# A change to a kernel

A Trainium2 kernel in raw Bass. Each change is traced through the code before it is run; then its result is given, and at the end why.

## The inputs

From the reference program:

~~~python
kernel_name = 'mk_adj_preln_d4_adj_r2_5a9217'
~~~

The reference program's inputs, by name, type and shape:

~~~text
x: float32 [2048, 128]
adj: float32 [2048, 2048]
L0_gnn_weight: float32 [128, 128]
L0_gnn_att_weight: float32 [4, 64]
L2_gnn_W: float32 [3, 128, 128]
L3_gnn_W: float32 [128, 128]
L3_gnn_a: float32 [1, 256]
~~~

## The kernel

This version passes the check below. Parts that the changes do not touch are left out, as marked.

~~~python
import math
import concourse.bass as bass
from concourse import mybir
from contextlib import ExitStack
F32 = mybir.dt.float32
F32R = mybir.dt.float32r
I32 = mybir.dt.int32
BF16 = mybir.dt.bfloat16
ALU = mybir.AluOpType
ACT = mybir.ActivationFunctionType
AX_X = mybir.AxisListType.X
P = 128
N = 2048
T = N // P
D = 128
H = 4
F = D // H
F1 = F + 1
HALF = N // 2
HT = T // 2
GT = 4
NG = T // GT
BANK = 512
PW = 3 * D + 2
PC = 3 * D + 1
WC = H * F1 + H
WP = D + 2 * H
PG = -(-T // 3)
CHUNKS = ((0, 6), (6, 13), (13, 16))
# ... lines 30 to 35 stand in the diff
TINY = 1.2e-38
KB = 1024
LOW = 1.25
def gnn_stack(nc, x, adj, w0, att0, w2, w3, a3, out):
    ctx = ExitStack()
    with ctx:
        def at(name, kb, shape, dt=F32):
            return nc.alloc_sbuf_tensor_at(name, shape, dt, offset=int((kb + LOW) * KB))
        def sem(name):
            return ctx.enter_context(nc.semaphore(name))
        A = at("A", 0, [P, T, N], BF16)
        ATr = at("ATr", 0, [P, T, HALF], F32R)
        AT = at("AT", 64, [P, T, N], BF16)
        X = at("X", 128, [P, T, D])
        WX = at("WX", 136, [P, T, WC])
        WH = WX[:, :, 0:H * F1].rearrange("p t (h f) -> p t h f", f=F1)
        B = 144.5
# ... lines 53 to 89 left out
        accs = [at(f"accs_{b}", B + 15.375 + 6.03125 * b, [P, GT, PC]) for b in range(2)]
        pcs2 = at("pcs2", 171.9375, [P, T, 2 * D], F32R)
        pcs = at("pcs", 187.9375, [P, T, PW], BF16)
        h1 = at("h1", B, [P, T, D])
        h2 = [at(f"h2_{b}", 200 + 2 * b, [P, GT, D]) for b in range(2)]
        Ar = [at(f"Ar_{b}", 8 * b, [P, T, P], F32R) for b in range(4)]
        pcs1 = at("pcs1", 32, [P, T, 2 * D], F32R)
# ... lines 97 to 99 left out
        hTs = [at(f"hTs_{b}", B + 64 + 2 * b, [P, BANK]) for b in range(2)]
# ... lines 101 to 106 left out
        zb = [at(f"zb_{b}", 168 + 4 * b, [P, HT, P]) for b in range(2)]
# ... lines 108 to 119 left out
        accs3 = [at(f"accs3_{b}", 152 + 6.03125 * b, [P, GT, PC]) for b in range(2)]
        pcs3 = at("pcs3", 176, [P, T, 2 * D], F32R)
# ... lines 122 to 191 left out
        bank = [ctx.enter_context(nc.psum_tensor(f"bank{i}", [P, BANK], F32)) for i in range(8)]
# ... lines 193 to 199 left out
        h_ready = sem("h_ready")
# ... lines 201 to 275 left out
        pieces_ready = sem("pieces_ready")
        ar_even = sem("ar_even")
        ar_odd = sem("ar_odd")
        mm_bank = sem("mm_bank")
        mm_copied = sem("mm_copied")
        shift_ready = sem("shift_ready")
        h1_ready = sem("h1_ready")
        acc_used = sem("acc_used")
# ... lines 284 to 306 left out
        CREDIT = {uv_free: 2, p_free: 2, oT_ready: 4, o_turned: 2, o_kept: 2, at_copied[0]: 2, at_copied[1]: 2, mm_copied: 2,
                  some_ready: 2, gathered: 2, w_copied: 2, e_copied: 2, pc_ready: 4,
                  g3_used: 2, e3_copied: 2, num3_bank: 8, acc_used: 2, t_ready: 4, att3_ready: 8, att3_used: 8, un3_kept: 2,
# ... lines 310 to 312 left out
        def choose(engine, layer, by_slots, over_all):
            first = layer == 0
            engine.wait_ge(choice, 2 if first else 3)
            flag = engine.alloc_register(f"dense_{layer}_" + str(engine.engine).split(".")[-1])
            engine.reg_load(flag, (dense if first else dense3)[0:1, 0:1])
# ... lines 318 to 321 left out
        def sweep(engine, tile_step):
            for it in range(2):
                tile_step(it, it)
            with engine.Fori(1, HT - 1) as g:
# ... lines 326 to 331 left out
        def rounds(engine, lead, follow):
# ... lines 333 to 336 left out
            with engine.Fori(0, T // 4 - 1) as g:
# ... lines 338 to 343 left out
        def steps(engine, lead, follow, turn=None):
            lead(0, 0, 0)
            for half in range(2):
                s0 = T * half
                with engine.Fori(0, HT - 1) as g:
                    for b in range(2):
                        lead(s0 + 2 * g + b + 1, 2 * g + b + 1, (b + 1) % 2)
                        follow(s0 + 2 * g + b, 2 * g + b, b, half)
                lead(s0 + T - 1, T - 1, 1)
                follow(s0 + T - 2, T - 2, 0, half)
                if half == 0:
                    if turn is not None:
                        turn()
                    lead(T, 0, 0)
                follow(s0 + T - 1, T - 1, 1, half)
        block = ctx.enter_context(nc.Block())
        @block.sync
        def _(sp):
            sp.dma_start(X[:, :, :], x.rearrange("(t p) f -> p t f", p=P)).then_inc(x_loaded, 16)
            def load(it, b):
                sp.dma_start(a32[b][:, :], adj[bass.ds(it * P, P), :]).then_inc(a_loaded[b], 16)
            for b in range(4):
                load(b, b)
            with sp.Fori(1, NG) as g:
# ... lines 368 to 373 left out
            def by_slots():
# ... lines 375 to 383 left out
                for b in range(2):
                    sp.wait_ge(g_kept[b], 16 * HT)
                    sp.wait_ge(a_kept[b], 16 * HT)
# ... lines 387 to 390 left out
                sp.wait_ge(acc_used, 2 * NG + 2)
# ... lines 392 to 427 left out
        def _(pool):
# ... lines 429 to 441 left out
            def rstd_of(layer):
                for q in range(NG):
                    ts = slice(GT * q, GT * q + GT)
                    pool.wait_ge(var_ready, NG * layer + q + 1)
                    nc.gpsimd.tensor_tensor(rstd[:, ts], var[:, ts], power[:, ts], ALU.pow).then_inc(rstd_ready, 1)
            def diagonal(dst, col, n):
# ... lines 448 to 451 left out
                nc.gpsimd.tensor_tensor(dst[:, :].rearrange("p (t q) -> p t q", q=P),
                                        ident[:, :].unsqueeze(1).to_broadcast([P, 4, P]),
                                        col.unsqueeze(2).to_broadcast([P, 4, P]), ALU.mult).then_inc(diag_ready, 1)
            rstd_of(0)
# ... lines 456 to 460 left out
            for q in range(4):
# ... lines 462 to 468 left out
                for k, (dst, x0, x1) in enumerate((
# ... lines 470 to 473 left out
                    if x1 is None:
                        step = nc.gpsimd.tensor_copy(dst, x0)
                    else:
                        step = nc.gpsimd.tensor_tensor(dst, x0, x1, ALU.subtract)
# ... lines 478 to 480 left out
            def over_all():
# ... lines 482 to 485 left out
                with pool.Fori(0, 2) as g:
                    for e in range(2):
                        h = 2 * g + e
                        pool.wait_ge(oT_ready, 4 * g + 2 * e + 2)
                        nc.gpsimd.tensor_copy(whc[e][:, :, :], WH[:, :, bass.ds(h, 1), :].rearrange("p t o f -> p t (o f)")).then_inc(cur_ready, 1)
                        nc.gpsimd.tensor_copy(cc[e][:, :], c1col[:, bass.ds(h, 1), :].rearrange("p o t -> p (o t)")).then_inc(cur_ready, 1)
                        nc.gpsimd.tensor_copy(cc2[e][:, :], c2col[:, bass.ds(h, 1), :].rearrange("p o t -> p (o t)")).then_inc(cur_ready, 1)
                        for half in range(2):
                            for k in range(4):
                                col = (pmcol, p2col)[k // 2]
                                t0 = HT * half + 4 * (k % 2)
                                diagonal(diag[k % 2], col[:, bass.ds(h, 1), t0:t0 + 4].rearrange("p o t -> p (o t)"),
                                         16 + 16 * g + 8 * e + 4 * half + k)
                pool.wait_ge(bc_bank, 48)
            def by_slots():
                for b in range(4):
                    nc.gpsimd.memset(zc[b][0:HP, NC - 1, :, :], 0.0).then_inc(zc_zero, 1)
                pool.sem_inc(diag_ready, 48)
                pool.wait_ge(zc_zero, 4)
            choose(pool, 0, by_slots, over_all)
            def rstd_group(layer, q):
                ts = slice(GT * q, GT * q + GT)
                pool.wait_ge(var_ready, NG * layer + q + 1)
                nc.gpsimd.tensor_tensor(rstd[:, ts], var[:, ts], power[:, ts], ALU.pow).then_inc(rstd_ready, 1)
            def even_tile(t, done):
# ... lines 511 to 523 stand in the diff
            rstd_group(3, NG - 1)
            for q in range(NG):
                t_diagonal(q)
            def over_all3():
                n0 = 52
                pool.wait_ge(logits_ready, 2)
                for b in range(2):
                    pool.wait_ge(g3_loaded[b], 16)
                    pool.wait_ge(a3_loaded[b], 16)
                pool.wait_ge(qt_ready, NG)
                pool.wait_ge(bc_bank, n0)
                pool.wait_ge(bc_copied, n0)
                for k in range(8):
                    diagonal(diag3[k % 2], (c3, r3)[k // 4][:, 4 * (k % 4):4 * (k % 4) + 4], n0 + k)
                pool.wait_ge(bc_bank, n0 + 8)
                pool.wait_ge(bc_copied, n0 + 8)
                def z_step(jt, s=None):
                    for q in range(2):
                        if s is not None:
# ... lines 543 to 545 left out
                        nc.gpsimd.tensor_tensor(zb[q][:, :, :],
                                                cB3[:, bass.ds(jt * P, P)].unsqueeze(1).to_broadcast([P, HT, P]),
                                                r3[:, HT * q:HT * q + HT].unsqueeze(2).to_broadcast([P, HT, P]),
                                                ALU.add).then_inc(z_ready, 1)
                def lo_step(s, jt, b):
                    for q in range(2):
                        pool.wait_ge(den_ready, 2 * s + q + 1)
                        qs = slice(HT * q, HT * q + HT)
# ... lines 554 to 560 left out
                def att_step(s, jt, b, half):
# ... lines 562 to 570 left out
            for t in range(0, T, 2):
                even_tile(t, 3 * T + max(0, t - 3))
        @block.scalar
        def _(act):
# ... lines 575 to 581 left out
            def convert(it):
                act.wait_ge(a_loaded[it % 4], 16 * (it // 4) + 16)
                nc.scalar.copy(A[:, it, :], a32[it % 4][:, :]).then_inc(a_ready, 1)
            def second_half(it):
                act.wait_ge(at_bank[1], it + 1)
                nc.scalar.copy(AT[:, HT:T, P * it:P * it + P],
                               bankb[2 * (it % 2) + 1][:, :].rearrange("p (j i) -> p j i", j=HT)).then_inc(at_copied[1], 1)
            def turned(q):
                act.wait_ge(hT_banks, q + 1)
                nc.scalar.copy(hT0[:, q * BANK:(q + 1) * BANK], bank[4 + q % 2][:, :]).then_inc(hT_ready, 1)
            convert(0)
            convert(1)
            turned(0)
            turned(1)
            convert(2)
            turned(2)
            turned(3)
# ... lines 599 to 611 left out
            def over_all():
                act.wait_ge(tau_stored, 16)
                for n in range(16):
                    act.wait_ge(bc_bank, n + 1)
                    nc.scalar.copy(cB[n // 4][:, (n % 4) * BANK:(n % 4 + 1) * BANK], bank[4 + n % 2][:, :]).then_inc(bc_copied, 1)
                with act.Fori(0, 2) as g:
                    for e in range(2):
                        for half in range(2):
                            u = 4 * g + 2 * e + half
                            for k in range(4):
                                n = 16 + 4 * u + k
                                lo = HALF * half + BANK * (k % 2)
                                act.wait_ge(bc_bank, n + 1)
                                nc.scalar.copy((pmB, p2B)[k // 2][:, lo:lo + BANK], bank[4 + k % 2][:, :]).then_inc(bc_copied, 1)
                            act.wait_ge(bc_copied, 16 + 4 * u + 4)
                            act.wait_ge(cur_ready, 6 * g + 3 * e + 3)
                            hs = slice(HALF * half, HALF * half + HALF)
# ... lines 629 to 634 left out
                            nc.scalar.copy(oT[half][:, 0:BANK], bank[2 * half][0:F1, :])
                            nc.scalar.copy(oT[half][:, BANK:HALF], bank[2 * half + 1][0:F1, :]).then_inc(oT_ready, 1)
# ... lines 637 to 644 left out
            def slot_copies(it, b):
                act.wait_ge(gathered, it + 3)
                act.wait_ge(pc_used, it + 1)
                nc.scalar.copy(wc[b][:, :, :].rearrange("p c w -> p (c w)"), bank[b % 2][:, 0:NC * WC]).then_inc(w_copied, 1)
# ... lines 649 to 651 left out
                nc.scalar.copy(ATc[b % 2][:, :, :].rearrange("p c i -> p (c i)"),
                               bank[2 + b % 2][:, 0:NC * P]).then_inc(e_copied, 1)
            def copy_output(it):
                act.wait_ge(pc_used, it + 5)
                if not isinstance(it, int):
                    apart(act)
                nc.scalar.copy(Oc[:, bass.ds(it, 1), :, :].rearrange("p o h f -> p (o h f)"),
                               bank[7][:, 0:H * F1]).then_inc(oc_copied, 1)
            def previous_output(it, b):
                if isinstance(it, int) and it == T - 1:
                    for k in range(2):
                        act.wait_ge(g_kept[k], 16 * HT)
                    for q in range(NG - 1):
                        relu(q)
                if not isinstance(it, int) or it > 0:
                    copy_output(it - 1)
            def by_slots():
                rounds(act, slot_copies, previous_output)
                copy_output(T - 1)
                for b in range(2):
# ... lines 672 to 705 stand in the diff
                        turned(q - 1)
                    if turned is not None and q >= 2:
                        projected(q - 2)
                if turned is not None:
                    projected(NG - 2)
                    turned(NG - 1)
                    projected(NG - 1)
            def turned_group(dst, use):
                def run(q):
                    act.wait_ge(hT_banks, 4 * use + q + 1)
                    if q >= 2:
                        act.wait_ge(proj_banks, GT * (q - 1) if use == 1 else T + 2 * q - 2)
                    nc.scalar.copy(dst[q % 2][:, :], bank[2 + q % 2][:, :]).then_inc(hT_ready, 1)
                return run
            def projected2(q):
                for t in range(GT * q, GT * q + GT):
                    act.wait_ge(proj_banks, t + 1)
                    nc.scalar.copy(ys[:, t, :], bank[4 + t % 4][:, 0:3 * D]).then_inc(proj_ready, 1)
            def projected3(q):
                act.wait_ge(proj_banks, T + 2 * q + 1)
                nc.scalar.copy(XW[:, GT * q:GT * q + 3, :].rearrange("p t f -> p (t f)"), bank[4][:, 0:3 * (D + 2)])
                nc.scalar.copy(XW[:, GT * q + 3, :], bank[7][:, 0:D + 2]).then_inc(proj_ready, 1)
                act.wait_ge(proj_ready, T + q + 1)
                ts = slice(GT * q, GT * q + GT)
                nc.scalar.activation(q3[:, ts].unsqueeze(2), XW[:, ts, D:D + 1], ACT.Exp, scale=0.99).then_inc(q3_ready, 1)
                act.wait_ge(proj_banks, T + 2 * q + 2)
                js = slice(q * BANK, q * BANK + BANK)
                half, k = HP * (q % 2), BANK * (q // 2)
# ... lines 734 to 740 stand in the diff
            for q in range(NG):
                act.wait_ge(bc_bank, 48 + q + 1)
                nc.scalar.copy(tB3[:, q * BANK:q * BANK + BANK], bank[6 - 4 * (q % 2)][:, :]).then_inc(bc_copied, 1)
            def broadcast_copies(n0):
                act.wait_ge(bc_copied, n0)
                for k in range(8):
                    act.wait_ge(bc_bank, n0 + k + 1)
                    nc.scalar.copy((cB3, rB3)[k // 4][:, (k % 4) * BANK:(k % 4 + 1) * BANK], bank[4 + k % 2][:, :]).then_inc(bc_copied, 1)
                act.wait_ge(bc_copied, n0 + 8)
            def over_all3():
                for b in range(2):
                    act.wait_ge(g3_loaded[b], 16)
                    act.wait_ge(a3_loaded[b], 16)
                broadcast_copies(52)
                def den_step(s, jt, b):
                    act.wait_ge(num_bank, 2 * s + 2)
                    for q in range(2):
# ... lines 758 to 761 left out
                        nc.scalar.copy(den_hi[b][:, HT * q:HT * q + HT, :], z).then_inc(den_ready, 1)
                def dT_step(s, jt, b, half):
                    for c in range(2):
                        act.wait_ge(att_ready, 2 * s + c + 1)
                        apart(act)
                        lo = HALF * half + BANK * c
                        nc.scalar.activation(dT[c][:, :], rB3[:, lo:lo + BANK], ACT.Exp, bias=c3[:, bass.ds(jt, 1)])
                        nc.scalar.activation(dv[c][:, :], rB3[:, lo:lo + BANK], ACT.Exp, bias=c3s[:, bass.ds(jt, 1)],
                                             scale=0.01).then_inc(dT_ready, 1)
                    act.wait_ge(att_free, s + 1)
                    nc.scalar.copy(xwc[b][:, :], XW[:, bass.ds(jt, 1), 0:D].rearrange("p o f -> p (o f)")).then_inc(xw_cur, 1)
                steps(act, den_step, dT_step)
                for q in range(4):
                    act.wait_ge(u_bank, q + 1)
                    nc.scalar.copy(uT[:, q * BANK:(q + 1) * BANK], bank[4 + q][:, :]).then_inc(uT_ready, 1)
                for q in range(4):
                    act.wait_ge(u_turned, q + 1)
                    nc.scalar.copy(Un[:, 4 * q:4 * q + 4, :].rearrange("p t f -> p (t f)"), bank[q][:, :]).then_inc(un_ready, 1)
# ... lines 780 to 786 left out
            def keep3(it, b):
# ... lines 788 to 790 left out
                nc.scalar.activation(Un[:, bass.ds(it, 1), :].rearrange("p o f -> p (o f)"), bank[6 + b][:, 0:D], ACT.Copy,
                                     scale=um3[:, bass.ds(it, 1)]).then_inc(un3_kept, 1)
# ... lines 793 to 805 left out
        def _(pe):
# ... lines 807 to 812 left out
            def turn_tile(it):
                pe.wait_ge(a_ready, it + 1)
                for grp in range(2):
                    pe.wait_ge(at_copied[grp], it + 1)
                    for k in range(HT):
                        jt = HT * grp + k
                        last = nc.tensor.transpose(bankb[2 * (it % 2) + grp][:, P * k:P * k + P],
                                                   A[:, it, P * jt:P * jt + P], identb[:, :])
                    last.then_inc(at_bank[grp], 1)
                pe.wait_ge(some_ready, it + 1)
                for jt in range(T):
                    last = nc.tensor.matmul(bank[6 + it % 2][:, jt:jt + 1], A[:, it, P * jt:P * jt + P], onesb[:, 0:1],
                                            start=True, stop=True)
                last.then_inc(edge_bank, 1)
            def turn_h(q):
                pe.wait_ge(h_ready, q + 1)
# ... lines 829 to 886 left out
            for first, end in CHUNKS:
                for jt in range(first, end - 1):
                    nc.tensor.matmul(ranks[:, :, jt + 1:end], onesb[:, :],
                                     some[:, :, jt:jt + 1].to_broadcast([P, T, end - 1 - jt]), start=False, stop=False)
# ... lines 891 to 897 left out
            def over_all():
                for n in range(16):
                    broadcast(diag, n, n % 2)
                with pe.Fori(0, 2) as g:
                    for e in range(2):
                        for half in range(2):
                            u = 4 * g + 2 * e + half
# ... lines 905 to 908 left out
                            for jt in range(T):
                                pe.wait_ge(p_ready, T * u + jt + 1)
                                for c in range(2):
                                    last = nc.tensor.matmul(bank[2 * half + c][0:F1, :], whc[e][:, jt, :],
# ... lines 913 to 917 left out
                            for t in range(HT):
                                last = nc.tensor.matmul(bank[6 + half][:, F1 * t:F1 * t + F1], oT[half][:, P * t:P * t + P],
                                                        ident[0:F1, 0:F1], start=True, stop=True)
                            last.then_inc(o_turned, 1)
            def gather(it, b):
# ... lines 923 to 925 left out
                for c, (first, end) in enumerate(CHUNKS):
                    for jt in range(first, end):
                        for k in range(3):
                            nc.tensor.matmul(bank[b % 2][:, WC * c:WC * c + WC], G[b % 2][:, jt, :], whp[:, jt, k, :],
                                             start=jt == first and k == 0, stop=jt == end - 1 and k == 2)
                        last = nc.tensor.matmul(bank[2 + b % 2][:, P * c:P * c + P], G[b % 2][:, jt, :],
                                                AT[:, jt, bass.ds(it * P, P)], start=jt == first, stop=jt == end - 1)
                last.then_inc(gathered, 1)
            def prepare(it, b):
                if not isinstance(it, int) or it < T - 1:
                    gather(it + 1, (b + 1) % 4)
            def slot_output(it, b):
                pe.wait_ge(pc_ready, it + 5)
                pe.wait_ge(w_copied, it + 3)
                if not isinstance(it, int) or it > 0:
                    pe.wait_ge(oc_copied, it)
                for h in range(H):
                    for c in range(NC):
                        last = nc.tensor.matmul(bank[7][:, F1 * h:F1 * h + F1], zc[b][:, c, h, :],
                                                wc[b][:, c, F1 * h:F1 * h + F1], start=c == 0, stop=c == NC - 1)
                last.then_inc(pc_used, 1)
            def by_slots():
                pe.wait_ge(pieces0_ready, 25)
                pe.wait_ge(zc_zero, 4)
                gather(0, 0)
# ... lines 951 to 990 stand in the diff
                    project(NG - 1)
            def turn_group(layer, use):
                def run(q):
                    pe.wait_ge(h_ready, NG * layer + q + 1)
                    if q >= 2:
                        pe.wait_ge(hT_ready, 4 * use + q - 1)
                    for k in range(GT):
                        last = nc.tensor.transpose(bank[2 + q % 2][:, P * k:P * k + P], (h2, h3)[use - 1][q % 2][:, k, :], ident[:, :])
                    last.then_inc(hT_banks, 1)
                return run
            def project2(q):
                pe.wait_ge(hT_ready, 4 + q + 1)
                for t in range(GT * q, GT * q + GT):
                    if t >= 4:
                        pe.wait_ge(proj_ready, t - 3)
                    k = t % GT
                    nc.tensor.matmul(bank[4 + t % 4][:, 0:3 * D], hTs[q % 2][:, P * k:P * k + P],
                                     W2[:, :, :].rearrange("p k o -> p (k o)"), start=True, stop=True).then_inc(proj_banks, 1)
            def project3(q):
                pe.wait_ge(hT_ready, 8 + q + 1)
                pe.wait_ge(proj_ready, T + q)
                for k in range(GT):
                    last = nc.tensor.matmul(bank[4 + 3 * (k // 3)][:, (D + 2) * (k % 3):(D + 2) * (k % 3) + D + 2],
                                            hTs3[q % 2][:, P * k:P * k + P], W3[:, :], start=True, stop=True)
# ... lines 1015 to 1025 stand in the diff
            def t_row(q):
                pe.wait_ge(diag_ready, 48 + q + 1)
                if q >= 2:
                    pe.wait_ge(bc_copied, 48 + q - 1)
                nc.tensor.matmul(bank[6 - 4 * (q % 2)][:, :], ones[:, :], diag3[q % 2][:, :], start=True,
                                 stop=True).then_inc(bc_bank, 1)
            t_row(0)
            t_row(1)
            pe.wait_ge(qt_ready, NG)
            def over_all3():
                t_row(2)
                t_row(3)
                pe.wait_ge(bc_copied, 52)
                for k in range(8):
                    broadcast(diag3, 52 + k, k % 2)
                pe.wait_ge(bc_copied, 60)
                for c in range(4):
                    last = nc.tensor.matmul(bank[4 + c][:, :], zeros[:, :], zeros[:, 0:1].to_broadcast([P, BANK]),
                                            start=True, stop=False)
                def num_step(s, jt, b):
                    pe.wait_ge(lo_ready, 2 * s + 2)
                    pe.wait_ge(num_free, 2 * s + 2)
                    for kt in range(T):
                        if isinstance(s, int) and s % T == 0:
                            pe.wait_ge(atr_ready, s + kt + 1)
                        for part, den in enumerate((den_hi, den_lo)):
                            for c in range(2):
                                last = nc.tensor.matmul(bank[2 * b + c][:, :], den[b][:, kt, :],
                                                        ATr[:, kt, BANK * c:BANK * c + BANK],
                                                        start=kt == 0 and part == 0, stop=kt == T - 1 and part == 1)
                                if kt == T - 1 and part == 1:
                                    last.then_inc(num_bank, 1)
                def u_step(s, jt, b, half):
                    pe.wait_ge(xw_cur, s + 1)
                    for c in range(2):
                        pe.wait_ge(att_ready, 2 * s + c + 3)
                        last = nc.tensor.matmul(bank[4 + 2 * half + c][:, :], xwc[b][:, :], mx[c][:, :], start=False,
# ... lines 1063 to 1075 left out
            def gather3(it, b):
                pe.wait_ge(g3_loaded[b], 8 * (it - b) + 16)
                pe.wait_ge(e3_copied, it + 1)
                for c, (first, end) in enumerate(CHUNKS):
                    for jt in range(first, end):
                        last = nc.tensor.matmul(bank[4 + b][:, 6 * c:6 * c + 6], G3[b][:, jt, :],
                                                rp[:, jt, :, :].rearrange("p w k -> p (w k)"),
                                                start=jt == first, stop=jt == end - 1)
                last.then_inc(g3_used, 1)
            def num3(it, b, p):
                pe.wait_ge(a3_loaded[b], 8 * (it - b) + 16)
                for part in range(NC - 1):
                    pe.wait_ge(denc_ready, 3 * it + part + 1)
                    for c in (2 * p, 2 * p + 1):
                        pe.wait_ge(t_ready, 4 * it + c + 1)
                        for k in range(4):
                            j0 = P * (4 * c + k)
                            nc.tensor.matmul(bank[c][:, P * k:P * k + P], denc[b][:, part, j0:j0 + P],
                                             ATc3[b][:, part, :], start=k == 0 and part == 0, stop=False,
                                             skip_group_check=True)
                pe.wait_ge(denc_ready, 3 * it + 3)
                for k in range(4):
                    j0 = BANK * p + P * k
                    for c in (2 * p, 2 * p + 1):
                        rows = slice(HP * (c % 2), HP * (c % 2) + HP)
                        last = nc.tensor.matmul(bank[c][:, P * k:P * k + P], denw[b][rows, j0:j0 + P],
                                                ATc3[b][rows, NC - 1, :], start=False, stop=k == 3, skip_group_check=True)
# ... lines 1103 to 1111 left out
                last.then_inc(att3_used, 1)
            def tile3(it, b):
                for p in range(2):
                    num3(it, b, p)
                    if within(it, -1):
                        u3(it - 1, 1 - b, 2 * p)
                        u3(it - 1, 1 - b, 2 * p + 1)
                if within(it, 2):
                    gather3(it + 2, b)
            def by_slots3():
                pe.wait_ge(rp_ready, 8)
                gather3(0, 0)
                t_row(2)
                gather3(1, 1)
                t_row(3)
                pe.wait_ge(bc_copied, 52)
                sweep(pe, tile3)
# ... lines 1129 to 1135 stand in the diff
            def then(instruction):
                done[0] += 1
                instruction.then_inc(vec, 1)
                dve.wait_ge(vec, done[0])
            def counted(by_slots, over_all):
                before, after = done[0], []
                def run(part):
                    done[0] = before
                    part()
                    after.append(done[0])
                    if done[0] < after[0]:
                        dve.sem_inc(vec, after[0] - done[0])
                    done[0] = after[0]
                return lambda: run(by_slots), lambda: run(over_all)
            def group(q):
                return slice(GT * q, GT * q + GT)
            def moments(q):
# ... lines 1153 to 1160 left out
            def normal(layer, q, dst):
                dve.wait_ge(rstd_ready, NG * layer + q + 1)
                for t in range(GT * q, GT * q + GT):
                    last = nc.vector.tensor_scalar(dst[:, t, :], X[:, t, :], mv[:, t, 0:1], rstd[:, t:t + 1],
                                                   ALU.subtract, ALU.mult)
                then(last)
                then(nc.vector.tensor_scalar(dst[:, group(q), :], dst[:, group(q), :], 0.0, None, ALU.max))
                dve.sem_inc(h_ready, 1)
            def split(src, dst, q, tmp):
                d = dst[:, group(q), :]
# ... lines 1171 to 1174 left out
                dve.sem_inc(pieces_ready, 1)
            def split_wide(src, dst, q):
                hi = dst[:, group(q), 0:D]
                then(nc.vector.tensor_copy(hi, src))
                then(nc.vector.tensor_tensor(dst[:, group(q), D:2 * D], src, hi.bitcast(F32), ALU.subtract))
                dve.sem_inc(pieces_ready, 1)
            def join_wide(src, q, dst):
                then(nc.vector.tensor_tensor(dst[:, :, :], src[q % 2][:, :, D:2 * D], src[q % 2][:, :, 0:D], ALU.add))
                dve.sem_inc(acc_used, 1)
            def normal_group(layer, use, q, ring):
# ... lines 1185 to 1193 left out
                dve.sem_inc(h_ready, 1)
            def join(src, number, q, dst):
                a = src[q % 2]
                then(nc.vector.tensor_tensor(dst[:, :, :], a[:, :, 2 * D:3 * D], a[:, :, D:2 * D], ALU.add))
                then(nc.vector.tensor_tensor(dst[:, :, :], dst[:, :, :], a[:, :, 0:D], ALU.add))
                dve.sem_inc(acc_used, 1)
# ... lines 1200 to 1203 left out
            def first_half(it):
                dve.wait_ge(at_bank[0], it + 1)
                nc.vector.tensor_copy(AT[:, 0:HT, P * it:P * it + P],
                                      bankb[2 * (it % 2)][:, :].rearrange("p (j i) -> p j i", j=HT)
# ... lines 1208 to 1305 left out
            def shift(q):
# ... lines 1307 to 1309 left out
                dve.sem_inc(h_ready, 1)
            def first_splits():
                then(nc.vector.memset(pcs[:, :, 3 * D:PW], 1.0))
                for q in range(NG - 1):
                    dve.wait_ge(h1_ready, q + 1)
                    split(h1[:, group(q), :], pcs, q, rest)
            def over_all():
# ... lines 1317 to 1321 left out
                for it in range(T):
                    for h in range(H):
                        then(nc.vector.tensor_tensor_reduce(out=junk[:, :], in0=A[:, it, :], in1=cB[h][:, :], scale=1.0,
# ... lines 1325 to 1341 left out
                with dve.Fori(0, 2) as g:
                    for e in range(2):
                        for half in range(2):
                            u = 4 * g + 2 * e + half
                            for jt in range(T):
# ... lines 1347 to 1352 left out
                                nc.vector.tensor_tensor(pb[b][:, :], ub[b][:, :], AT[:, jt, HALF * half:HALF * half + HALF],
# ... lines 1354 to 1357 left out
                            nc.vector.tensor_copy(O[:, HT * half:HT * half + HT, bass.ds(2 * g + e, 1), :].rearrange("p t o f -> p t (o f)"),
                                                  bank[6 + half][:, 0:HT * F1].rearrange("p (t f) -> p t f", f=F1)
# ... lines 1360 to 1390 left out
            def by_slots():
# ... lines 1392 to 1405 left out
                for b in range(2):
                    dve.wait_ge(g_kept[b], 16 * HT)
                    dve.wait_ge(a_kept[b], 16 * HT)
# ... lines 1409 to 1412 left out
            one_hot(0, 0)
            one_hot(1, 1)
            choose(dve, 0, *counted(by_slots, over_all))
            shift(NG - 1)
            dve.wait_ge(h1_ready, NG)
            split(h1[:, group(NG - 1), :], pcs, NG - 1, rest)
            def layer1(q):
                dve.wait_ge(mm_copied, GT * q + GT + 2)
                gq = group(q)
                dg = accs[q % 2][:, :, 3 * D:PC].rearrange("p t o -> p (t o)")
                then(nc.vector.tensor_scalar(inv[:, gq], dg, 0.0, None, ALU.is_equal))
                then(nc.vector.tensor_tensor(deg[:, gq], dg, inv[:, gq], ALU.add))
                then(nc.vector.reciprocal(deg[:, gq], deg[:, gq]))
                then(nc.vector.tensor_scalar(inv[:, gq], dg, 0.0, None, ALU.not_equal))
                then(nc.vector.tensor_tensor(inv[:, gq], inv[:, gq], deg[:, gq], ALU.mult))
                join(accs, 0, q, sg)
                then(nc.vector.tensor_tensor(sg[:, :, :], sg[:, :, :], inv[:, gq].unsqueeze(2).to_broadcast([P, GT, D]),
# ... lines 1430 to 1445 stand in the diff
                then(nc.vector.scalar_tensor_tensor(sg[:, :, :], sg[:, :, :], 2.0, ys[:, group(q), D:2 * D], ALU.mult,
                                                    ALU.add))
                split_wide(sg[:, :, :], pcs1, q)
            def layer2(q):
                dve.wait_ge(mm_copied, 2 * T + GT * q + GT + 2)
                join_wide(accs2, q, sg3)
                then(nc.vector.tensor_tensor(sg3[:, :, :], sg3[:, :, :], ys[:, group(q), 0:D], ALU.add))
                then(nc.vector.tensor_tensor(X[:, group(q), :], X[:, group(q), :], sg3[:, :, :], ALU.add))
                moments(q)
                normal_group(3, 2, q, h3)
            nc.vector.tensor_copy(last3[:, :, 0:1], zeros[:, 0:NC].unsqueeze(2)).then_inc(rp_ready, 1)
            nc.vector.tensor_copy(last3[:, :, 1:2], ident[:, P - 1:P].to_broadcast([P, NC]).unsqueeze(2)).then_inc(rp_ready, 1)
            dve.wait_ge(rp_ready, 2)
            def scaled(q0, q1):
                dve.wait_ge(proj_ready, T + q1)
                ts = slice(GT * q0, GT * q1)
                part = 1.0 / (1 << HALVINGS)
# ... lines 1463 to 1500 left out
            def over_all3():
                def narrow(half, tiles):
                    for kt in tiles:
                        nc.vector.tensor_copy(ATr[:, kt, :], AT[:, kt, HALF * half:HALF * half + HALF]).then_inc(atr_ready, 1)
# ... lines 1505 to 1510 left out
                def rec_step(s, jt, b, half):
# ... lines 1512 to 1528 left out
                for q in range(NG - 1):
                    split_wide(Un[:, group(q), :], pcs3, q)
            def edges3(it, b):
                dve.wait_ge(g3_used, it + 3)
                pieces = bank[4 + b][:, 0:6 * NC].rearrange("p (c w k) -> p c w k", w=2, k=3)
# ... lines 1534 to 1536 left out
                nc.vector.tensor_tensor(ul, last3[:, :, :].unsqueeze(3), pieces[:, :, :, 2:3], ALU.add).then_inc(rc_seq, 1)
                dve.wait_ge(rc_seq, 3 * it + 1)
                nc.vector.tensor_tensor(ul, ul, pieces[:, :, :, 1:2], ALU.add).then_inc(rc_seq, 1)
                dve.wait_ge(rc_seq, 3 * it + 2)
                nc.vector.tensor_tensor(ul, ul, pieces[:, :, :, 0:1], ALU.add).then_inc(rc_seq, 1)
# ... lines 1542 to 1549 left out
            def own3(it, b):
# ... lines 1551 to 1554 left out
                nc.vector.tensor_tensor(dTc[b][:, :, :],
                                        tB3[:, bass.ds(it * P, P)].unsqueeze(1).to_broadcast([P, T, P]),
# ... lines 1557 to 1574 left out
            def tile3(it, b):
                for c in range(4):
# ... lines 1577 to 1587 left out
                    if not within(it, 1) and c < NG - 1:
                        if c == 0:
                            dve.wait_ge(un3_kept, GT * (NG - 1) + 2)
                        split_wide(Un[:, group(c), :], pcs3, c)
# ... lines 1592 to 1605 left out
            split_wide(Un[:, group(NG - 1), :], pcs3, NG - 1)
            for q in range(NG):
                dve.wait_ge(mm_copied, 3 * T + GT * q + GT + 2)
# ... lines 1609 to 1627 left out
~~~

## The check

Each version is built for the chip and then run in the instruction-level simulator with its race detector on. The run must end, and the outputs must be finite and agree with the reference within bounds. A version can fail by a data race, a semaphore race, a deadlock, NaN or inf, wrong values, a read of memory that it has not written, or a refusal by the build. The simulator fills memory that was never written with NaN and refuses most reads of bytes that still belong to an earlier tile. The race detector takes semaphore waits and drains, with what follows from them, as order. Queue order serves between TensorE's matmuls and transposes, except in the row-tile case below; on another engine it does not order a compute instruction's write after an earlier compute instruction's read, whatever the distance. It also counts as data races, when nothing orders them, two engines on one PSUM bank and 32-partition quadrant, reads included; two matmuls from different row tiles of one tiling mode into one bank and quadrant; and two Pool instructions in which different Q7 cores both read or both write the same 16 partitions, the cores being counted from each operand's start partition. A wait on an engine's compute instruction covers its earlier compute instructions. Most reads of SBUF or PSUM bytes last written under another tensor's name are refused, padding included.

## Change 1, to the kernel above

~~~diff
--- before.py
+++ after.py
@@ -30,6 +30,8 @@
 HP = P // 2
 JW = CHUNKS[2][0]
 NC = len(CHUNKS)
+EARLY = T - GT
+AHEAD = 6
 EPS = 1e-5
 TAYLOR = 11
 HALVINGS = 3
@@ -511,13 +513,20 @@
                 pool.wait_ge(mm_bank, done)
                 nc.gpsimd.tensor_copy(Ar[t % 4][:, :, :], AT[:, :, t * P:t * P + P]).then_inc(ar_even, 1)
             rstd_of(1)
-            rstd_of(2)
-            for t in range(0, T, 2):
-                even_tile(t, T + max(0, t - 3))
+            for q in range(NG - 1):
+                rstd_group(2, q)
+            for t in (0, 2):
+                even_tile(t, T)
+            rstd_group(2, NG - 1)
+            pool.wait_ge(h_ready, 3 * NG)
+            for t in range(4, T, 2):
+                even_tile(t, T + t - 3)
             for t in range(0, T, 2):
                 even_tile(t, 2 * T + t - 3)
-                if t % 4 == 2 and t >= 6:
-                    rstd_group(3, t // 4 - 1)
+                if t in (2 * GT, 3 * GT):
+                    rstd_group(3, t // GT - 2)
+                    pool.wait_ge(h_ready, 3 * NG + t // GT - 1)
+            rstd_group(3, NG - 2)
             def t_diagonal(q):
                 pool.wait_ge(exp3_ready, q + 1)
                 diagonal(diag3[q % 2], t3[:, slice(GT * q, GT * q + GT)], 48 + q)
@@ -672,34 +681,39 @@
                     act.wait_ge(a_kept[b], 16 * HT)
                 act.sem_inc(bc_copied, 48)
             choose(act, 0, by_slots, over_all)
-            def products(dst, number, columns, turned=None, projected=None):
-                for q in range(NG):
-                    act.wait_ge(acc_used, NG * number + q + 1)
-                    with act.Fori(0, GT // 2) as g:
-                        for b in range(2):
-                            act.wait_ge(mm_bank, T * number + GT * q + 2 * g + b + 1)
-                            nc.scalar.copy(dst[q % 2][:, bass.ds(2 * g + b, 1), 0:columns].rearrange("p o n -> p (o n)"),
-                                           bank[b][:, 0:columns]).then_inc(mm_copied, 1)
-                    if turned is not None and q >= 1:
-                        turned(q - 1)
-                    if turned is not None and q >= 2:
-                        projected(q - 2)
-                if turned is not None:
-                    projected(NG - 2)
-                    turned(NG - 1)
-                    projected(NG - 1)
+            def first_products(turned, projected):
+                for t in range(T):
+                    q = t // GT
+                    if t % GT == 0:
+                        act.wait_ge(acc_used, q + 1)
+                    act.wait_ge(mm_bank, t + 1)
+                    nc.scalar.copy(accs[q % 2][:, t % GT, 0:PC],
+                                   bank[t if t < AHEAD else (t - AHEAD) % 2][:, 0:PC]).then_inc(mm_copied, 1)
+                    if t == 2 * GT - 1:
+                        turned(0)
+                    if t == 3 * GT - 1:
+                        turned(1)
+                        projected(0)
+                turned(2)
+                projected(1)
+                projected(2)
+                odd_tile(1, T)
+                turned(NG - 1)
+                projected(NG - 1)
             def odd_tile(t, done):
                 act.wait_ge(mm_bank, done)
                 nc.scalar.copy(Ar[t % 4][:, :, :], AT[:, :, t * P:t * P + P]).then_inc(ar_odd, 1)
             def wide_products(dst, number, turned=None, projected=None):
                 for t in (1, 3):
-                    odd_tile(t, T * number + (0 if number != 2 else t - 3))
+                    if number != 1 or t == 3:
+                        odd_tile(t, T * number + (0 if number != 2 else t - 3))
                 for q in range(NG):
                     act.wait_ge(acc_used, NG * number + q + 1)
                     for k in range(GT):
                         t = GT * q + k
                         act.wait_ge(mm_bank, T * number + t + 1)
-                        nc.scalar.copy(dst[q % 2][:, k, 0:2 * D], bank[t % 2][:, 0:2 * D]).then_inc(mm_copied, 1)
+                        half = 2 * D * (t // 2 % 2)
+                        nc.scalar.copy(dst[q % 2][:, k, 0:2 * D], bank[t % 2][:, half:half + 2 * D]).then_inc(mm_copied, 1)
                         if k % 2 == 1 and t + 4 < T:
                             odd_tile(t + 4, T * number + t + 1)
                     if turned is not None and q >= 1:
@@ -734,7 +748,7 @@
                 nc.scalar.activation(qBw[half:half + HP, k:k + BANK], bank[5][half:half + HP, :], ACT.Exp, scale=0.99)
                 nc.scalar.activation(qB3[:, js], bank[5][:, :], ACT.Exp, scale=0.99).then_inc(qt_ready, 1)
             relu(NG - 1)
-            products(accs, 0, PC, turned_group(hTs, 1), projected2)
+            first_products(turned_group(hTs, 1), projected2)
             wide_products(accs, 1)
             nc.scalar.preload_act_table_set("natural_log_exp_and_others")
             wide_products(accs2, 2, turned_group(hTs3, 2), projected3)
@@ -951,40 +965,50 @@
                 rounds(pe, prepare, slot_output)
                 pe.sem_inc(bc_bank, 48)
             choose(pe, 0, by_slots, over_all)
-            def product(adjacency, pieces, number, columns, turn=None, project=None):
+            def first_part(t, b, first, end):
+                for kt in range(first, end):
+                    last = nc.tensor.matmul(bank[b][:, 0:PC], A[:, kt, t * P:t * P + P], pcs[:, kt, 0:PC],
+                                            start=kt == 0, stop=kt == T - 1)
+                return last
+            def first_product(turn, project):
+                pe.wait_ge(pieces_ready, NG - 1)
+                for t in range(AHEAD):
+                    first_part(t, t, 0, EARLY)
+                pe.wait_ge(pieces_ready, NG)
+                for t in range(AHEAD):
+                    first_part(t, t, EARLY, T).then_inc(mm_bank, 1)
+                for t in range(AHEAD, T):
+                    pe.wait_ge(mm_copied, t - 3 if t < AHEAD + 2 else t + 1)
+                    first_part(t, (t - AHEAD) % 2, 0, T).then_inc(mm_bank, 1)
+                    if t == 2 * GT - 1:
+                        turn(0)
+                    if t == 3 * GT - 1:
+                        turn(1)
+                        project(0)
+                turn(2)
+                project(1)
+                project(2)
+            def wide_part(pieces, number, t, first, end):
+                half = 2 * D * (t // 2 % 2)
+                shared = t == 2 and number < 3
+                for kt in range(first, end):
+                    last = nc.tensor.matmul(bank[t % 2][:, half:half + 2 * D], Ar[t % 4][:, kt, :], pieces[:, kt, :],
+                                            start=kt == 0 and not shared, stop=kt == T - 1, skip_group_check=True)
+                return last
+            def tile_waits(number, t):
+                pe.wait_ge((ar_even, ar_odd)[t % 2], HT * (number - 1) + t // 2 + 1)
+                pe.wait_ge(mm_copied, max(T * number + t - 1, T + 2))
+            def wide_rest(pieces, number, begun, turn=None, project=None):
                 pe.wait_ge(pieces_ready, NG * number + NG)
-                for q in range(NG):
-                    with pe.Fori(0, GT // 2) as g:
-                        for b in range(2):
-                            pe.wait_ge(mm_copied, T * number + GT * q + 2 * g + b + 1)
-                            for kt in range(T):
-                                last = nc.tensor.matmul(bank[b][:, 0:columns],
-                                                        adjacency[:, kt, bass.ds((GT * q + 2 * g + b) * P, P)],
-                                                        pieces[:, kt, 0:columns], start=kt == 0, stop=kt == T - 1)
-                            last.then_inc(mm_bank, 1)
-                    if turn is not None and q >= 1:
-                        turn(q - 1)
-                    if turn is not None and q >= 2:
-                        project(q - 2)
-                if turn is not None:
-                    project(NG - 2)
-                    turn(NG - 1)
-                    project(NG - 1)
-            def wide_product(pieces, number, turn=None, project=None):
-                pe.wait_ge(pieces_ready, NG * number + NG)
-                for q in range(NG):
-                    for k in range(GT):
-                        t = GT * q + k
-                        pe.wait_ge((ar_even, ar_odd)[t % 2], HT * (number - 1) + t // 2 + 1)
-                        pe.wait_ge(mm_copied, T * number + t + 1)
-                        for kt in range(T):
-                            last = nc.tensor.matmul(bank[t % 2][:, 0:2 * D], Ar[t % 4][:, kt, :], pieces[:, kt, :],
-                                                    start=kt == 0, stop=kt == T - 1)
-                        last.then_inc(mm_bank, 1)
-                    if turn is not None and q >= 1:
-                        turn(q - 1)
-                    if turn is not None and q >= 2:
-                        project(q - 2)
+                for t in range(begun):
+                    wide_part(pieces, number, t, EARLY, T).then_inc(mm_bank, 1)
+                for t in range(begun, T):
+                    tile_waits(number, t)
+                    wide_part(pieces, number, t, 0, T).then_inc(mm_bank, 1)
+                    if turn is not None and t in (2 * GT - 1, 3 * GT - 1, T - 1):
+                        turn(t // GT - 1)
+                    if turn is not None and t in (3 * GT - 1, T - 1):
+                        project(t // GT - 2)
                 if turn is not None:
                     project(NG - 2)
                     turn(NG - 1)
@@ -1015,11 +1039,26 @@
                 last.then_inc(proj_banks, 1)
                 pe.wait_ge(qt_ready, q)
                 nc.tensor.matmul(bank[5][:, :], a3B[:, 0, :], hTs3[q % 2][:, :], start=True, stop=True).then_inc(proj_banks, 1)
-            product(A, pcs, 0, PC, turn_group(2, 1), project2)
-            wide_product(pcs2, 1)
+            turn2 = turn_group(2, 1)
+            first_product(turn2, project2)
+            for t in (0, 2):
+                tile_waits(1, t)
+                for q in range(NG - 1):
+                    pe.wait_ge(pieces_ready, NG + q + 1)
+                    wide_part(pcs2, 1, t, GT * q, GT * q + GT)
+            turn2(NG - 1)
+            tile_waits(1, 1)
+            wide_part(pcs2, 1, 1, 0, GT)
+            project2(NG - 1)
+            wide_part(pcs2, 1, 1, GT, EARLY)
+            wide_rest(pcs2, 1, 3)
+            pe.wait_ge(pieces_ready, 2 * NG + NG - 1)
+            for t in range(3):
+                tile_waits(2, t)
+                wide_part(pcs1, 2, t, 0, EARLY)
             pe.wait_ge(proj_ready, T)
             pe.wait_ge(w3_ready, 1)
-            wide_product(pcs1, 2, turn_group(3, 2), project3)
+            wide_rest(pcs1, 2, 3, turn_group(3, 2), project3)
             pe.wait_ge(proj_ready, T + NG)
             pe.wait_ge(over_ready, 2)
             nc.tensor.matmul(bank[7][:, 0:1], ones[:, :], over3[:, :], start=True, stop=True).then_inc(over_bank, 1)
@@ -1129,7 +1168,7 @@
                 for c in range(4):
                     u3(T - 1, 1, c)
             choose(pe, 3, by_slots3, over_all3)
-            wide_product(pcs3, 3)
+            wide_rest(pcs3, 3, 0)
         @block.vector
         def _(dve):
             done = [0]
@@ -1430,16 +1469,18 @@
                                              ALU.mult))
                 then(nc.vector.tensor_tensor(X[:, gq, :], X[:, gq, :], sg[:, :, :], ALU.add))
                 moments(q)
+                if q == NG - 1:
+                    first_pieces(q - 1)
                 normal_group(2, 1, q, h2)
             def first_pieces(q):
                 dve.wait_ge(proj_ready, GT * q + GT)
                 split_wide(ys[:, group(q), 2 * D:3 * D], pcs2, q)
-            for q in range(NG):
+            for q in range(NG - 1):
                 layer1(q)
-                if q >= 2:
-                    first_pieces(q - 2)
-            for q in range(NG - 2, NG):
+            for q in range(NG - 2):
                 first_pieces(q)
+            layer1(NG - 1)
+            first_pieces(NG - 1)
             for q in range(NG):
                 dve.wait_ge(mm_copied, T + GT * q + GT + 2)
                 join_wide(accs, q, sg)
~~~

### Trace

1. The hunks in order.
- Constants: `EARLY` = 12 and `AHEAD` = 6.
- Pool: `rstd_group(2, q)` calls, even tiles 0 and 2 at `mm_bank` 16, a new wait `h_ready` >= 12, later even tiles, and regrouped layer 3 rstd calls.
- Act: `first_products` reads banks 0 to 5, then alternates banks 0 and 1. `wide_products` reads half `2*D*(t//2%2)` of bank `t%2`.
- Act call site: `first_products(...)` replaces `products(...)`.
- PE: `first_part`, `first_product`, `wide_part`, `tile_waits` and `wide_rest`, touching `mm_copied`, `mm_bank`, `ar_even`, `ar_odd` and `pieces_ready`.
- PE call sites: parts of products 1 and 2 begun early, and product 3 through `wide_rest(pcs3, 3, 0)`.
- DVE: `first_pieces(2)` moves inside `layer1(3)`, and the other calls are reordered.

2. Meaning of `mm_copied`. `CREDIT` gives it 2. The unchanged DVE line `dve.wait_ge(mm_copied, GT * q + GT + 2)` reads it the same way: 4(q+1) copies plus 2. So a wait for value v covers v - 2 copies. The removed PE wait `T * number + t + 1` covered t - 1 copies of the product, tiles 0 to t-2, which is the previous user of bank `t%2`.

3. First product. Does a tile overwrite an uncopied bank? Tiles 0 to 5 take banks 0 to 5. Tile 6 takes bank 0 and waits 3, so one copy is done, tile 0. Tile 7 takes bank 1 and waits 4, two copies. Tile 8 takes bank 0 and waits 9, seven copies, including tile 6. Tile 15 takes bank 1 and waits 16, fourteen copies, up to tile 13. The Act side reads `bank[t if t < AHEAD else (t - AHEAD) % 2]`, the same map. Each early group spans kt 0 to 11 and then 12 to 15 in its own bank, with one start, so its written bits survive. Closed by these thresholds.

4. Banks 2 to 7 beside the first product. `turn(0)` writes bank 2 after tile 7. It waits on `h_ready` 9, which follows `layer1(0)`, which waits `mm_copied` 6, four copies, so tile 2 has left bank 2. `turn(1)` writes bank 3 after eight copies. `project(0)` writes banks 4 to 7 after tile 11, whose wait of 12 covers ten copies, tiles 4 and 5 included. No bank is shared there.

5. Can this phase hang? Act calls `turned(0)` after copy 7; DVE needs only four copies for `layer1(0)`, and Pool has issued `rstd_group(2, 0)` ahead of the even tiles. Act's copy of tile 8 waits `acc_used` 3, met by two credits plus the join in `layer1(0)`. `layer1(3)` waits 18, all sixteen copies. Its inner `first_pieces(2)` waits `proj_ready` 12, supplied by `projected(2)` before Act waits for group 3's turn. Pool's `rstd_group(2, 3)` follows even tiles 0 and 2, which wait for `mm_bank` 16. PE reaches all sixteen without that rstd. `pool.wait_ge(h_ready, 3 * NG)` comes after that rstd is issued. No cycle appears in these lines.

6. Two groups in one bank. Tile 0 starts bank 0, columns 0:256; tile 2 takes columns 256:512 with `start` false because `shared`. The Trainium skill's PSUM page says a `first_mm` matmul clears the bits of the whole 2 KiB bank in its quadrants and not the data, so tile 2's first write overwrites and later ones add. Tile 3 has start true on bank 1, but tile 1 has received kt 12 to 15 by then. In product 3, tile 2 may start itself since tile 0 is complete. The values are sound in this respect.

7. Bank ownership across the halves. `tile_waits` waits `max(T * number + t - 1, T + 2)`. For number = 1, t = 3 this is max(18, 18) = 18, that is sixteen copies, all from product 0, and none from product 1. The other wait is `ar_odd` >= 2. Act raises it by `odd_tile(1, T)` and `odd_tile(3, ...)`, both issued before its first copy of product 1. Can PE then write bank 1 while Act reads it?

8. Follow that case. `wide_rest(pcs2, 1, 3)` finishes tiles 0, 1 and 2, raising `mm_bank` to 17, 18 and 19. Act's copy of tile 1 waits for 18 and reads `bank[1][:, 0:256]`. PE, past tile 2's four remaining matmuls, issues tile 3: `bank[1][:, 256:512]`, all 128 partitions, waiting on nothing from that copy. The bytes are disjoint, but bank and all four quadrants are the same. Act's `mm_bank` wait orders tile 1's matmul before the read; it does not order the read before tile 3's matmul.

9. Does another edge supply that order? `ar_odd` value 2 precedes the copy. `pieces_ready` was waited at 8, from `first_pieces(3)`, which needs product 0 only. Even Ar tiles come from Pool, gated by `mm_bank` and by `h_ready` 12, which is also layer 2 work. None follows the copy of tile 1, so the pair remains unordered.

10. Middle trip: number = 1, t = 8 waits 23, twenty-one copies, so tiles 0 to 4 of product 1. Tile 6, also in bank 0, may still be being read. Its Ar tile comes from Pool at `mm_bank` 21. For t = 9, `ar_odd` 5 follows the copy of tile 5, not that of tile 7. Last trip, t = 15: the wait is 30, twenty-eight copies, tiles 0 to 11; tile 13 in bank 1 is uncovered. Product 2's tile 0 waits 31, leaving product 1's tile 14 in bank 0 uncovered, and `pieces_ready` 11 adds only group 2's copies. The threshold protects the same half, never the other half of the same bank.

11. Remaining storage. Ar at 0 to 32 KiB lies over A, but tiles 0 to 3 wait for `mm_bank` 16, after every matmul on A. In product 1, tile 4 refills `Ar[0]` at `mm_bank` 17, after tile 0's last read. The bodies of `normal_group` and `moments` are partly left out, but the bank conflict does not rest on them.

12. Weighing. Synchronisation outside the halves holds in the printed lines, and the accumulation bits work. The PSUM page states that two different engines on one bank and quadrant collide even at disjoint columns, and the check counts this as a data race. The first unordered pair is tile 3's matmuls in product 1 against Act's copy of tile 1 in bank 1, and similar pairs recur. The expected first failure is a data race.

Verdict before the run: it fails with a data race (chance of passing: 6 in 100).

### Result

The version failed with a data race.

~~~text
PsumBankConflict: PSUM bank conflict (core 0): Activation READ(bank0) and the earlier PE WRITE(bank0) both use PSUM bank 0, partitions 0-31, and nothing orders them: the earlier instruction is PE instruction #2136 and engine Activation is only synchronized with PE instructions through #2128.
Prior Instruction I-5394 :  PE Matmult out=[dt.float32@bank0_set+256:[[512, 128], [1, 256]]] in=[dt.float32r@pcs2_113_set+3840:[[4096, 128], [1, 256]], dt.float32r@Ar_2_120_set+1920:[[2048, 128], [1, 128]]] start_tensor_calc=False stop_tensor_calc=True tile_size=(128, 128) tile_position=(0, 0)  update:S[mm_bank]++1
Current Instruction I-1954 : ACT TensorCopy wait:S[mm_bank]>=17 out=[dt.float32@accs_0_111_set:[[1540, 128], [1, 256]]] in=[dt.float32@bank0_set:[[512, 128], [1, 256]]]  update:S[mm_copied]++1
~~~

## Trying a fix

Act's copy waits `mm_bank` >= 17, tile 0 of product 1, and reads bank0, columns 0:256. Prior PE I-5394 writes bank0 from 256: `Ar_2`, pcs2 offset 3840 = 15*256, so tile 2's kt 15. Value 17 covers PE through #2128; tile 1's four matmuls and tile 2's four lead to #2136. Steps 7 to 10 found this kind, but not this pair. `half` in `wide_part` sets it off. Waiting for tile 0's copy before tile 2's early part would deadlock: tile 0 is unfinished then. Early tile 2 needs its own bank: bank 2 is free, since `project2(2)` waited `hT_ready` 7 and `turn(0)` of product 2 comes after tile 7. All other tiles need the copy of tile t-2, wait `T*number + t + 1`, which also mends tile 3 onwards and product 3.

~~~diff
--- before.py
+++ after.py
@@ -713,6 +713,6 @@
                         t = GT * q + k
                         act.wait_ge(mm_bank, T * number + t + 1)
-                        half = 2 * D * (t // 2 % 2)
-                        nc.scalar.copy(dst[q % 2][:, k, 0:2 * D], bank[t % 2][:, half:half + 2 * D]).then_inc(mm_copied, 1)
+                        b = 2 if t == 2 and number < 3 else t % 2
+                        nc.scalar.copy(dst[q % 2][:, k, 0:2 * D], bank[b][:, 0:2 * D]).then_inc(mm_copied, 1)
                         if k % 2 == 1 and t + 4 < T:
                             odd_tile(t + 4, T * number + t + 1)
@@ -990,13 +990,12 @@
                 project(2)
             def wide_part(pieces, number, t, first, end):
-                half = 2 * D * (t // 2 % 2)
-                shared = t == 2 and number < 3
+                b = 2 if t == 2 and number < 3 else t % 2
                 for kt in range(first, end):
-                    last = nc.tensor.matmul(bank[t % 2][:, half:half + 2 * D], Ar[t % 4][:, kt, :], pieces[:, kt, :],
-                                            start=kt == 0 and not shared, stop=kt == T - 1, skip_group_check=True)
+                    last = nc.tensor.matmul(bank[b][:, 0:2 * D], Ar[t % 4][:, kt, :], pieces[:, kt, :],
+                                            start=kt == 0, stop=kt == T - 1)
                 return last
             def tile_waits(number, t):
                 pe.wait_ge((ar_even, ar_odd)[t % 2], HT * (number - 1) + t // 2 + 1)
-                pe.wait_ge(mm_copied, max(T * number + t - 1, T + 2))
+                pe.wait_ge(mm_copied, T * number + (2 if t == 2 and number < 3 else t + 1))
             def wide_rest(pieces, number, begun, turn=None, project=None):
                 pe.wait_ge(pieces_ready, NG * number + NG)
~~~

Tile 2 no longer touches bank 0 while tile 0 awaits its copy. Tiles 3 and 4 wait for two and three copies, and each later tile for that of t-2. Early tiles 0 to 2 wait at most for the preceding product's sixteen copies, so no cycle appears. `turn(0)` finds bank 2 copied. The risk left is a second fault that the early failure hid, in `normal_group`, the storage overlays or the layer 3 waits; the printed lines favour a pass. Chance of passing: 81 in 100.

The patched version passed the check.

The run confirms that every conflict the check finds is gone, with the early parts of products 1 and 2 kept; the patched version was not run on a chip. The patch cures the fault and gives up packing two tiles into one bank. "All other tiles need the copy of tile t-2" is false for tile 4 of products 1 and 2: bank 0 was last tile 0's, so its wait covers two copies more than the bank needs. "Early tile 2 needs its own bank" is false too. Tile 2's early part comes before tile 0's last matmul in the PE queue, so Act's wait for `mm_bank` 17 already orders it before the read. In the printed lines a wait for the copy of tile 0 before tile 2's last four matmuls would order the reported pair with both tiles in bank 0, and it would not deadlock, since tile 0 is finished by then. That version was not run.

## Why change 1 failed

The deciding rule is in the check: two engines on one PSUM bank and 32-partition quadrant need order, reads included, whatever the columns. The Trainium skill's PSUM page measures this pairing as a collision even at disjoint columns, with wrong reads, so a chip would be harmed if the accesses overlap (not run). Before the change `T * number + t + 1` put the copy of tile t-2, the bank's previous user, ahead of each tile.

The trace in hindsight. Steps 7 to 10 decided it: the half-bank threshold does not cover tile t-2, the last user of the other half. Step 12 is false in "The first unordered pair is tile 3's matmuls". The reported and earlier pair is tile 2's last four matmuls against the copy of tile 0. Step 8 passed over it with "finishes tiles 0, 1 and 2" and looked only at tile 3. The loop `for t in range(begun)` has no `mm_copied` wait, so nothing puts the copy of tile 0 ahead of tile 2's last matmuls; the threshold of step 7 governs the pairs from tile 3 on. The other recounts hold: 18 gives sixteen copies, 23 gives twenty-one, 30 gives twenty-eight, and 31 leaves tile 14 uncovered. The patched version keeps the first product's code, which supports steps 3 to 5 for the simulator. The tile 3 pair was not itself reported, but its missing order follows from the printed waits, and the patched wait supplies it.

To carry over. When two accumulators are packed into halves of one PSUM bank, check that each engine's copy of one half is ordered against matmuls into the other half, including pre-begun tiles finished in a loop without waits.
